# A change to a kernel

A Trainium2 kernel in raw Bass. Each change is traced through the code before it is run; then its result is given, and at the end why.

## The inputs

From the reference program:

~~~python
kernel_name = 'mk_seq_postln_d2_jaxref_r8_c25c16'
~~~

The reference program's inputs, by name, type and shape:

~~~text
L0_attn_x: float32 [8, 256, 128]
L0_attn_Wqkv: float32 [128, 384]
L0_attn_bqkv: float32 [384]
L0_attn_Wproj: float32 [128, 128]
L0_attn_bproj: float32 [128]
L0_ffn_W_exp: float32 [128, 512]
L0_ffn_b_exp: float32 [512]
L0_ffn_up_weights: float32 [9, 256, 2, 2]
L0_ffn_up_bias: float32 [512]
L0_ffn_down_weights: float32 [9, 256, 2, 2]
L0_ffn_W_con: float32 [512, 128]
L0_ffn_b_con: float32 [128]
L0_ffn_down_bias: float32 [128]
L1_attn_Wqa: float32 [128, 64]
L1_attn_Wqb: float32 [64, 128]
L1_attn_Wkva: float32 [128, 32]
L1_attn_Wkvb: float32 [32, 64]
L1_attn_Wout: float32 [128, 128]
L1_attn_bout: float32 [128]
L1_ffn_w_gate: int32 [384, 128]
L1_ffn_w_up: int32 [384, 128]
L1_ffn_w_down: int32 [128, 384]
~~~

## The kernel

This version passes the check below. Parts that the changes do not touch are left out, as marked.

~~~python
import numpy as np
import concourse.bass as bass
from concourse import mybir
from contextlib import ExitStack
NB = 8
T = 256
W = 128
P = 128
H = 16
D = W // H
TOK = NB * T
NT = TOK // P
QT = T // P
HU = 512
HC = HU // P
LOW = 7
HS = 384
SC = HS // P
DEQUANT = float(np.float32(1.0 / 127.0))
QLORA, KVLORA, KVH = 64, 32, 4
FT = 512
NF = TOK // FT
FS = FT // P
EPS = 1e-5
SCALE = float(D) ** -0.5
MASKED = -1e30
BATCHES = 2 * NB
HEADS = BATCHES * H
QUADS = HEADS // 4
STRIPS, GROUPS, STRIP = 4, 4, 32
ROWS, MAXROW = D, STRIP - 1
QK_RING, V_RING, E_RING, S_RING = 4, 3, 4, 3
VCOL, VPAD = 32, 264
FAC = 2 ** (LOW + 1) - 2
LEAD = 14
AT_QK, AT_QKIN, AT_ROPE = -42, -28, -34
AT_MT, AT_V, AT_PV = (-6, 2), 6, (12, 20)
AT_T, AT_ATT, AT_PROJ, AT_LN, AT_XT = 22, 24, 26, 28, 32
AT_UP1, AT_DN1, AT_LN1 = (34, 40, 44), 46, 50
AT_UP0, AT_GELU, AT_DN0, AT_LN0, AT_XT0 = (50, 56, 62, 66), 66, (72, 78), 80, 84
BXU, BXD, TURN, JOIN, BV, XB_AT, WF_AT, LATE = (4, 6), 16, 32, 22, 0, 14, 38, -2
FIRST, FINAL = AT_QK, HEADS + 40
STEPS = range(FIRST, FINAL, 2)
FIRST_AT, EARLY, FILL = (FIRST, FIRST, -14, -12), (None, -8, 0), 8
def batch_at(g, offset, layers=(0, 1)):
    b, rest = divmod(g - offset, H)
    return b if rest == 0 and 0 <= b < BATCHES and b // NB in layers else None
def projected_at(g):
    if g in EARLY:
        return EARLY.index(g)
    b = batch_at(g, AT_QK)
    return b if b is not None and b >= len(EARLY) else None
def loads_of(b):
    return b // QK_RING + (1 if b % QK_RING else 0)
def half_at(g, offsets):
    for t in range(2):
        if (b := batch_at(g, offsets[t])) is not None:
            return 2 * b + t
    return None
def tile_at(g, offset):
    n, rest = divmod(g - offset, 2 * H)
    return n if rest == 0 and 0 <= n < NF else None
def block_kernel(nc, x_nat, x_t, ones, wfirst, bfirst, wqk0, wv0, bqk0, bv0, wproj, bproj, u0, d0, fac_u, fac_d, bfw, bup, bcon, bdown,
                 wqa_t, wqb, wkva_t, wkvb, wout, bout, rope_c, rope_s, wi_all, ident, causal, out):
    F32, I32 = mybir.dt.float32, mybir.dt.int32
    ALU = mybir.AluOpType
    ACT = mybir.ActivationFunctionType
    AX = mybir.AxisListType
    ctx = ExitStack()
    with ctx:
        def sb(name, shape, dt=F32):
            return ctx.enter_context(nc.sbuf_tensor(name, shape, dt))
        def sem(name):
            return ctx.enter_context(nc.semaphore(name))
# ... lines 75 to 109 left out
        id32 = sb("id32", [P, P])
# ... lines 111 to 115 left out
        qk = sb("qk", [P, 2, 2, T])
        ry = sb("ry", [P, 2, T])
        rs = sb("rs", [P, 2, T])
        QK = sb("QK", [P, QK_RING, GROUPS, 2, T])
        V = sb("V", [P, V_RING, 4, VPAD])
        mx = sb("mx", [P, 2, QT, 8])
        mt = sb("mt", [8, 2, T])
        masked_s = sb("masked_s", [P, 2, T + P])
        E = sb("E", [P, E_RING, 4, 2 * T])
        O = sb("O", [P, 2, 2, T])
        rec = sb("rec", [P, 4 * QT * 2, 2])
        at = sb("at", [P, QT, W])
        att = sb("att", [P, T])
        NA, N0, N1 = [{"r": sb(f"r_{k}", [P, n, W]), "stats": sb(f"stats_{k}", [P, n, 6]), "mv": sb(f"mv_{k}", [P, n, 2]),
                       "ve": sb(f"ve_{k}", [P, n]), "nm": sb(f"nm_{k}", [P, n]), "rstd": sb(f"rstd_{k}", [P, n]),
                       "ln": sb(f"ln_{k}", [P, 2, n, W])}
                      for k, n in (("a", QT), ("f", FS), ("g", QT))]
        hid0 = sb("hid0", [P, HC, FT])
        hid1 = sb("hid1", [P, 2, SC, T])
        th = sb("th", [P, 2, T])
        gated = sb("gated", [P, 2, T])
        SM = [ctx.enter_context(nc.psum_tensor(f"SM{i}", [P, 512], F32)) for i in range(S_RING)]
        ST = [ctx.enter_context(nc.psum_tensor(f"ST{i}", [P, 512], F32)) for i in range(S_RING)]
        G = [ctx.enter_context(nc.psum_tensor(f"G{i}", [P, 512], F32)) for i in range(2)]
# ... lines 140 to 142 left out
        bv_ps, filled = sem("bv_ps"), sem("filled")
        idle_ready, first_ps, first_out = sem("idle_ready"), sem("first_ps"), sem("first_out")
        path_ready = [sem(f"path_ready{i}") for i in range(2)]
        mid_ready = sem("mid_ready")
        bx_ps, bx_out, bd_ps, bd_out = sem("bx_ps"), sem("bx_out"), sem("bd_ps"), sem("bd_out")
        up_ready, wup_ps, wup_ready, bhid_ready = sem("up_ready"), sem("wup_ps"), sem("wup_ready"), sem("bhid_ready")
        wl1_ps, wl1_ready, wf_ready = sem("wl1_ps"), sem("wl1_ready"), sem("wf_ready")
        pool_chain, dve_chain, act_chain = sem("pool_chain"), sem("dve_chain"), sem("act_chain")
        A = {n: sem(f"a_{n}") for n in (
            "qk_ps", "qk_out", "y_out", "rotated", "v_ps", "v_ready", "sm_ps", "max_done", "mt_ps", "mt_ready",
            "st_ps", "exp_done", "masked", "pv_ps", "t_ps", "at_ready", "att_ps", "att_ready", "proj_ps",
            "res_done", "var_ready", "ln_ready", "xt_ps", "xt_ready", "xb_ready")}
        F0 = {n: sem(f"f0_{n}") for n in (
            "up_ps", "pre_ready", "hid_ready", "down_ps", "res_done", "var_ready", "ln_ready", "xt_ps", "xt_ready", "xb_ready")}
        F1 = {n: sem(f"f1_{n}") for n in (
            "up_ps", "th_ready", "hid_ready", "down_ps", "res_done", "var_ready", "ln_ready")}
        A["o_ready"] = [sem(f"a_o_ready{t}") for t in range(2)]
        qk_in = [sem(f"qk_in{i}") for i in range(QK_RING)]
        ones_in = [sem(f"ones_in{i}") for i in range(QK_RING)]
        m_in = [sem(f"m_in{i}") for i in range(4)]
        swapped = [sem(f"swapped{i}") for i in range(2)]
        stored = [sem(f"stored{i}") for i in range(2)]
        g_bank = {}
        block = ctx.enter_context(nc.Block())
        def over_partitions(vec):
            return vec.rearrange("(a n) -> a n", a=1).broadcast_to([P, W])
        def layer(b):
            return b // NB
        def place(m):
            b, h = divmod(m, H)
            return b, h // STRIPS, h % STRIPS
        @block.sync
        def _(sp):
# ... lines 176 to 179 left out
            sp.dma_start(xt[:, T:TOK], x_t[:, T:TOK]).then_inc(ld["x"], 16)
            sp.dma_start(id32[:, :], ident).then_inc(ld["id"], 16)
            sp.dma_start(wv_sb[:, :], wv0).then_inc(ld["v"], 16)
            loads = [(ld["up"], facs[0][:, :, :], fac_u), (ld["up"], u_sb[:, :, :], u0),
# ... lines 184 to 199 left out
            for g in STEPS:
# ... lines 201 to 203 left out
                if b is not None:
# ... lines 205 to 210 left out
                    else:
                        sp.wait_ge(A["st_ps"], H * (b - QK_RING + 1))
                    for j in range(STRIPS):
                        sp.dma_start(QK[STRIP * j:STRIP * j + ROWS, b % QK_RING, :, :, :], qk[j:P:STRIPS, b % 2, :, :])\
# ... lines 215 to 229 left out
                if (b := batch_at(g - 2, AT_LN1, (1,))) is not None:
                    i = b - NB
                    sp.wait_ge(F1["ln_ready"], i + 1)
                    sp.dma_start(out[:, i * QT:(i + 1) * QT, :], N1["ln"][:, i % 2, :, :]).then_inc(stored[i % 2], 16)
            for i in range(2):
                sp.wait_ge(stored[i], 16 * NB // 2)
        @block.tensor
        def _(pe):
            claims = []
            def claim(task, semaphore, value):
                if len(claims) >= 2:
                    pe.wait_ge(*claims[-2])
                bank = G[len(claims) % 2]
                claims.append((semaphore, value))
                g_bank[task] = bank
                return bank
            def max_scores(m, c):
                b, r, j = place(m)
                if c == 1:
                    if b == 0 and j == 0:
                        pe.wait_ge(first_out, 2 * (r + 1))
                    elif m % H == 0:
                        pe.wait_ge(qk_in[b % QK_RING], 16 * STRIPS * loads_of(b))
                    if m >= S_RING:
                        pe.wait_ge(A["max_done"], m - S_RING + 1)
# ... lines 255 to 263 left out
            def exp_scores(m, c):
                b, r, j = place(m)
                if c == 0:
# ... lines 267 to 271 left out
                    if m >= S_RING:
                        pe.wait_ge(A["exp_done"], m - S_RING + 1)
                    else:
                        pe.wait_ge(filled, m + FILL - S_RING + 1)
# ... lines 276 to 279 left out
                if c == 1:
                    ins.then_inc(A["st_ps"], 1)
            def filler(m, c):
                j = m % STRIPS
                rows = slice(STRIP * j, STRIP * j + MAXROW)
                if c == 0 and m >= S_RING - FILL:
                    pe.wait_ge(filled, m + FILL - S_RING + 1)
                ins = nc.tensor.matmul(ST[m % S_RING][:, c * T:(c + 1) * T], QK[rows, 0, 0, 1, c * P:(c + 1) * P],
                                       QK[rows, 0, 0, 0, :], start=True, stop=True)
                if c == 1:
                    ins.then_inc(filled, 1)
            def scores(g):
                for long in range(2):
                    for m in (g + LEAD, g + LEAD + 1):
                        if 0 <= m < HEADS:
                            max_scores(m, 1 - long)
                    for m in (g, g + 1):
                        if 0 <= m < HEADS:
                            exp_scores(m, long)
                        elif -FILL <= m < 0:
                            filler(m, long)
# ... lines 301 to 303 left out
            for g in STEPS:
# ... lines 305 to 331 left out
                for r in range(GROUPS):
                    if g == FIRST_AT[r]:
# ... lines 334 to 341 left out
                        ins.then_inc(first_ps, 1)
                if (n := half_at(g, AT_MT)) is not None:
                    bank = claim(("mt", n), A["mt_ready"], n + 1)
                    if n == 0:
                        pe.wait_ge(ld["id"], 16)
                    pe.wait_ge(A["max_done"], 8 * (n + 1))
                    for q in range(QT):
                        ins = nc.tensor.transpose(bank[0:8, q * P:(q + 1) * P], mx[:, n % 2, q, :], id32[:, :])
                    ins.then_inc(A["mt_ps"], 1)
                if (b := batch_at(g, AT_T)) is not None:
                    bank = claim(("t", b), A["at_ready"], b + 1)
                    for t in range(2):
                        pe.wait_ge(A["o_ready"][t], b + 1)
                    for q in range(QT):
                        for t in range(2):
                            ins = nc.tensor.transpose(bank[:, (2 * q + t) * P:(2 * q + t + 1) * P],
                                                      O[:, b % 2, t, q * P:(q + 1) * P], id32[:, :])
                    ins.then_inc(A["t_ps"], 1)
                for c in range(HC):
                    if (n := tile_at(g, AT_UP0[c])) is not None:
                        bank = claim(("up0", n, c), F0["pre_ready"], HC * n + c + 1)
                        if c == 0:
                            pe.wait_ge(A["xt_ready"], 2 * (n + 1))
                            if n == 0:
                                pe.wait_ge(wup_ready, 1)
                        nc.tensor.matmul(bank[:, :], wup[:, c * P:(c + 1) * P], xt[:, n * FT:(n + 1) * FT],
                                         start=True, stop=True).then_inc(F0["up_ps"], 1)
                for c in range(SC):
# ... lines 370 to 380 left out
                for half_tile in range(2):
                    if (n := tile_at(g, AT_DN0[half_tile])) is not None:
# ... lines 383 to 392 left out
                        ins.then_inc(F0["down_ps"], 1)
                if (b := batch_at(g, AT_DN1, (1,))) is not None:
                    i = b - NB
                    bank = claim(("dn1", i), F1["res_done"], i + 1)
                    pe.wait_ge(F1["hid_ready"], SC * (i + 1))
                    for q in range(QT):
                        for c in range(SC):
                            ins = nc.tensor.matmul(bank[:, q * W:(q + 1) * W], hid1[:, i % 2, c, q * P:(q + 1) * P],
                                                   wf[:, 2, c * W:(c + 1) * W], start=(c == 0), stop=(c == SC - 1))
                    ins.then_inc(F1["down_ps"], 1)
                if (b := batch_at(g, AT_ATT)) is not None:
                    bank = claim(("att", b), A["att_ready"], b + 1)
                    pe.wait_ge(A["at_ready"], b + 1)
                    for q in range(QT):
                        ins = nc.tensor.transpose(bank[:, q * P:(q + 1) * P], at[:, q, :], id32[:, :])
                    ins.then_inc(A["att_ps"], 1)
                if (b := batch_at(g, AT_PROJ)) is not None:
                    bank = claim(("proj", b), A["res_done"], b + 1)
                    pe.wait_ge(A["att_ready"], b + 1)
                    if b == 0:
                        pe.wait_ge(ld["bv"], 32)
                    elif b == NB:
                        pe.wait_ge(ld["next"], 64)
                    for q in range(QT):
                        ins = nc.tensor.matmul(bank[:, q * P:(q + 1) * P], att[:, q * P:(q + 1) * P],
                                               (wproj_sb if layer(b) == 0 else wout_sb)[:, :], start=True, stop=True)
                    ins.then_inc(A["proj_ps"], 1)
                if (b := batch_at(g, AT_XT)) is not None:
                    bank = claim(("xt", b), A["xt_ready"], b + 1)
# ... lines 422 to 424 left out
                    ins.then_inc(A["xt_ps"], 1)
                if (n := tile_at(g, AT_XT0)) is not None:
                    bank = claim(("xt0", n), F0["xt_ready"], n + 1)
                    pe.wait_ge(F0["ln_ready"], n + 1)
                    for s in range(FS):
                        ins = nc.tensor.transpose(bank[:, s * P:(s + 1) * P], N0["ln"][:, n % 2, s, :], id32[:, :])
                    ins.then_inc(F0["xt_ps"], 1)
                if (n := half_at(g, AT_PV)) is not None:
                    b, t = divmod(n, 2)
                    bank = claim(("pv", n), A["o_ready"][t], b + 1)
                    if layer(b) == 0:
                        pe.wait_ge(A["exp_done"], 8 * (n + 1))
                    else:
                        pe.wait_ge(A["masked"], 4 * (n - 2 * NB + 1))
                    if t == 0:
                        pe.wait_ge(A["v_ready"], b + 1)
                    for e in range(2):
                        for k in range(QT):
                            q0 = k * P if layer(b) == 1 else 0
                            for j in range(STRIPS):
                                col = VPAD * 2 * k + 256 * e + VCOL * (STRIPS * t + j)
                                values = V[:, b % V_RING, :, :].rearrange("p x c -> p (x c)")[:, col:col + VCOL]
                                ins = nc.tensor.matmul(bank[VCOL * j:VCOL * (j + 1), q0:T], values,
                                                       E[:, (2 * n + e) % E_RING, j, k * T:(k + 1) * T - q0],
                                                       start=(e == 0 and k == 0), stop=(e == 1 and k == QT - 1))
                    ins.then_inc(A["pv_ps"], 1)
                if g == BV:
                    bank = claim("bv", bproj_ready, 1)
                    pe.wait_ge(bv_ready, 1)
                    pe.wait_ge(ld["bv"], 32)
                    nc.tensor.matmul(bank[:, 0:W], bv_all[:, :], wproj_sb[:, :], start=True, stop=True).then_inc(bv_ps, 1)
                if g == JOIN:
                    bank = claim("join", wl1_ready, 1)
                    pe.wait_ge(ld["l1"], 64)
                    nc.tensor.matmul(bank[:, 0:W], wqa_sb[:, :], wqb_sb[:, :], start=True, stop=True)
                    nc.tensor.matmul(bank[:, W:3 * W], wkva_sb[:, :], wkvb_sb[:, :], start=True, stop=True).then_inc(wl1_ps, 1)
                for i in range(2):
                    if g == BXU[i]:
# ... lines 463 to 483 left out
        def _(act):
# ... lines 485 to 488 left out
            for g in STEPS:
                for m in (g, g + 1):
                    if 0 <= m < HEADS:
                        a, j = divmod(m, 4)
                        b = m // H
                        act.wait_ge(A["st_ps"], m + 1)
                        if a >= E_RING:
                            act.wait_ge(A["pv_ps"], (a - E_RING) // 2 + 1)
                        n = 2 * T if layer(b) == 0 else T + P
                        act.activation(E[:, a % E_RING, j, 0:n], ST[m % S_RING][:, 0:n], ACT.Exp, scale=SCALE)\
                            .then_inc(A["exp_done"], 1)
                if (n := half_at(g, AT_MT)) is not None:
                    act.wait_ge(A["mt_ps"], n + 1)
                    if n >= 2:
                        act.wait_ge(m_in[(n - 2) % 4], 16 * ((n - 2) // 4 + 1))
                    act.activation(mt[:, n % 2, :], g_bank["mt", n][0:8, 0:T], ACT.Copy).then_inc(A["mt_ready"], 1)
                for c in range(SC):
                    if (b := batch_at(g, AT_UP1[c], (1,))) is not None:
                        i = SC * (b - NB) + c
                        act.wait_ge(F1["up_ps"], i + 1)
                        if i >= 2:
                            act.wait_ge(F1["hid_ready"], i - 1)
                        act.activation(th[:, i % 2, :], g_bank["up1", b - NB, c][:, 0:T], ACT.Tanh, scale=0.5)\
                            .then_inc(F1["th_ready"], 1)
                if (b := batch_at(g, AT_ATT)) is not None:
                    act.wait_ge(A["att_ps"], b + 1)
                    if b:
                        act.wait_ge(A["proj_ps"], b)
                    act.activation(att[:, :], g_bank["att", b][:, 0:T], ACT.Copy).then_inc(A["att_ready"], 1)
                if (b := batch_at(g, AT_XT)) is not None:
                    act.wait_ge(A["xt_ps"], b + 1)
                    x0 = (b % NB) * T
                    act.activation(xt[:, x0:x0 + T], g_bank["xt", b][:, 0:T], ACT.Copy).then_inc(A["xt_ready"], 1)
                if (n := tile_at(g, AT_XT0)) is not None:
                    act.wait_ge(F0["xt_ps"], n + 1)
                    act.activation(xt[:, n * FT:(n + 1) * FT], g_bank["xt0", n][:, :], ACT.Copy).then_inc(F0["xt_ready"], 1)
                for r in range(GROUPS):
                    if g == FIRST_AT[r]:
# ... lines 527 to 532 left out
                if (b := projected_at(g)) is not None:
                    act.wait_ge(A["qk_ps"], b)
                    if layer(b) == 0:
                        if b >= 3:
                            act.wait_ge(qk_in[(b - 2) % QK_RING], 16 * STRIPS * loads_of(b - 2))
                        elif b == 1:
                            act.wait_ge(ld["qk"], 32)
# ... lines 540 to 542 left out
                    else:
                        if b > NB:
                            act.wait_ge(A["rotated"], b - NB)
                        act.activation(ry[:, :, :], g_bank["qk", b][:, :].rearrange("p (s t) -> p s t", s=2), ACT.Copy)\
                            .then_inc(A["y_out"], 1)
                if (b := batch_at(g, AT_V)) is not None:
                    act.wait_ge(A["v_ps"], b + 1)
                    if b >= V_RING:
                        act.wait_ge(A["pv_ps"], 2 * (b - V_RING + 1))
                    elif b == 0:
                        act.wait_ge(v_clean, 3)
                    values = V[:, b % V_RING, :, 0:256].rearrange("p x (s c) -> p x s c", c=VCOL)[:, :, :, 0:D]
                    act.activation(values, g_bank["v", b][:, 0:T].rearrange("p (x s d) -> p x s d", x=4, d=D), ACT.Copy)\
                        .then_inc(A["v_ready"], 1)
                if (n := half_at(g, AT_PV)) is not None:
                    b, t = divmod(n, 2)
                    if t == 0:
                        act.wait_ge(A["pv_ps"], n + 1)
                        if b >= 2:
                            act.wait_ge(A["t_ps"], b - 1)
                        act.activation(O[:, b % 2, t, :], g_bank["pv", n][:, 0:T], ACT.Copy).then_inc(A["o_ready"][t], 1)
                if (n := tile_at(g, AT_GELU)) is not None:
                    act.wait_ge(F0["pre_ready"], HC * (n + 1))
                    act.activation(hid0[:, :, :], hid0[:, :, :], ACT.Gelu).then_inc(F0["hid_ready"], 1)
                if g == JOIN:
                    act.wait_ge(wl1_ps, 1)
                    act.activation(wl1[:, :, :], g_bank["join"][:, 0:3 * W].rearrange("p (s w) -> p s w", s=3), ACT.Copy)\
                        .then_inc(wl1_ready, 1)
                for i in range(2):
                    if g == BXU[i]:
                        act.wait_ge(bx_ps, i + 1)
                        act.activation(up[0][:, 2 * i:2 * i + 2, :],
                                       g_bank["bxu", i][:, 0:2 * (W + 1)].rearrange("p (c w) -> p c w", c=2), ACT.Copy).then_inc(bx_out, 1)
                if g == BXD:
                    act.wait_ge(bd_ps, 1)
                    act.activation(down[:, :, :], g_bank["bxd"][:, :].rearrange("p (c w) -> p c w", c=HC), ACT.Copy).then_inc(bd_out, 1)
                if g == TURN:
                    act.wait_ge(wup_ps, 1)
                    act.activation(wup[:, :], g_bank["turn"][:, :], ACT.Copy).then_inc(wup_ready, 1)
        @block.vector
        def _(dve):
            links = [0]
            def link(ins):
                links[0] += 1
                ins.then_inc(dve_chain, 1)
                dve.wait_ge(dve_chain, links[0])
            def statistics(N, first, n, var_ready):
                for s in range(first, first + n):
                    ins = nc.vector.bn_stats(N["stats"][:, s, :], N["r"][:, s, :])
                link(ins)
                for s in range(first, first + n):
                    ins = nc.vector.bn_aggr(N["mv"][:, s, :], N["stats"][:, s, :])
                ins.then_inc(var_ready, 1)
            nc.vector.memset(idle[:, :], 0.0).then_inc(idle_ready, 1)
            nc.vector.memset(V[:, :, :, :], 0.0).then_inc(v_clean, 1)
            dve.wait_ge(v_clean, 1)
            for e in range(2):
# ... lines 600 to 603 left out
            for g in STEPS:
                for m in (g + LEAD, g + LEAD + 1):
# ... lines 606 to 617 left out
                    else:
                        if m == NB * H:
                            dve.wait_ge(ld["rope"], 48)
                        if m >= NB * H + 2:
                            dve.wait_ge(A["max_done"], m - 1)
                        for q, lo, hi in ((1, 0, T), (0, T, T + P)):
                            ins = nc.vector.tensor_tensor_reduce(
                                out=masked_s[:, m % 2, lo:hi], in0=bank[:, lo:hi], in1=mask_sb[:, T + lo - hi:T], scale=-1.0,
                                scalar=3.0e38, op0=ALU.add, op1=ALU.min, accum_out=mx[:, n % 2, q, i:i + 1])
                    ins.then_inc(A["max_done"], 1)
                if (b := batch_at(g, AT_PV[1])) is not None:
                    dve.wait_ge(A["pv_ps"], 2 * (b + 1))
                    if b >= 2:
                        dve.wait_ge(A["t_ps"], b - 1)
                    nc.vector.tensor_copy(O[:, b % 2, 1, :], g_bank["pv", 2 * b + 1][:, 0:T]).then_inc(A["o_ready"][1], 1)
                if (b := batch_at(g, AT_T)) is not None:
                    dve.wait_ge(A["t_ps"], b + 1)
                    found = g_bank["t", b][:, :].rearrange("p (x c) -> p x c", c=VCOL)
                    link(nc.vector.reciprocal(rec[:, :, :], found[:, :, 2 * D:2 * D + 2]))
                    if b:
                        dve.wait_ge(A["att_ps"], b)
                    nc.vector.tensor_tensor(at[:, :, :].rearrange("p q (x e d) -> p (q x) e d", e=2, d=D),
                                            found[:, :, 0:2 * D].rearrange("p x (e d) -> p x e d", d=D),
                                            rec[:, :, :].unsqueeze(3).broadcast_to([P, 16, 2, D]), ALU.mult).then_inc(A["at_ready"], 1)
                for c in range(HC):
                    if (n := tile_at(g, AT_UP0[c])) is not None:
                        if n == 0 and c == 0:
                            dve.wait_ge(bhid_ready, 1)
                        if n and c == 0:
                            dve.wait_ge(F0["down_ps"], 2 * n)
                        dve.wait_ge(F0["up_ps"], HC * n + c + 1)
                        nc.vector.tensor_scalar(hid0[:, c, :], g_bank["up0", n, c][:, :], bhid[:, c:c + 1], None, ALU.add)\
                            .then_inc(F0["pre_ready"], 1)
                for c in range(SC):
# ... lines 652 to 675 left out
                if (b := batch_at(g, AT_DN1, (1,))) is not None:
# ... lines 677 to 681 left out
                    nc.vector.tensor_tensor(N1["r"][:, :, :], g_bank["dn1", i][:, 0:T].rearrange("p (q w) -> p q w", q=QT),
                                            xb[:, QT * i:QT * (i + 1), :], ALU.add).then_inc(F1["res_done"], 1)
                    dve.wait_ge(F1["res_done"], i + 1)
                    statistics(N1, 0, QT, F1["var_ready"])
                if (b := batch_at(g, AT_PROJ)) is not None:
                    dve.wait_ge(A["proj_ps"], b + 1)
                    if b == 0:
                        dve.wait_ge(xb0_ready, 1)
                    if layer(b) == 1 and b % 2 == 0:
                        dve.wait_ge(F0["xb_ready"], (b - NB) // 2 + 1)
                    if b:
                        dve.wait_ge(A["ln_ready"], b)
                    x0 = QT * (b % NB)
                    nc.vector.tensor_tensor(NA["r"][:, :, :], g_bank["proj", b][:, 0:T].rearrange("p (q w) -> p q w", q=QT),
                                            xb[:, x0:x0 + QT, :], ALU.add).then_inc(A["res_done"], 1)
                    dve.wait_ge(A["res_done"], b + 1)
                    statistics(NA, 0, QT, A["var_ready"])
                if g == BV - 2:
                    dve.wait_ge(ld["id"], 16)
                    dve.wait_ge(ld["bvc"], 16)
                    nc.vector.tensor_scalar(bv_all[:, :], id32[:, :], 0.0, bv_sb[:, 0:1], ALU.mult, ALU.add).then_inc(bv_ready, 1)
                if g == BV:
                    dve.wait_ge(bv_ps, 1)
                    nc.vector.tensor_tensor(bproj_sb[:, :], g_bank["bv"][:, 0:W], bproj_sb[:, :], ALU.add).then_inc(bproj_ready, 1)
        @block.gpsimd
        def _(pool):
            links = [0]
            def link(ins):
                links[0] += 1
                ins.then_inc(pool_chain, 1)
                pool.wait_ge(pool_chain, links[0])
            def normalise(N, n, parity, ln_ready):
                nc.gpsimd.tensor_scalar(N["nm"][:, :], N["mv"][:, :, 0], -1.0, 0.0, ALU.mult, ALU.add)
                link(nc.gpsimd.tensor_scalar(N["ve"][:, :], N["mv"][:, :, 1], 1.0, EPS, ALU.mult, ALU.add))
                link(nc.gpsimd.tensor_tensor(N["rstd"][:, :], N["ve"][:, :], half[:, 0:n], ALU.pow))
                for s in range(n):
                    ins = nc.gpsimd.tensor_scalar(N["ln"][:, parity, s, :], N["r"][:, s, :], N["nm"][:, s:s + 1],
                                                  N["rstd"][:, s:s + 1], ALU.add, ALU.mult)
                ins.then_inc(ln_ready, 1)
# ... lines 721 to 733 left out
            def mix(src, dst, c, stage, n, done):
                def weight(i, chunks=slice(0, HC)):
                    w = bfw_sb[:, c, stage, i, chunks].unsqueeze(2)
                    return w.broadcast_to([P, w.shape[1], n])
                nc.gpsimd.tensor_tensor(own[:, :, 0:n], src, weight(0), ALU.mult)
                pairs = (slice(0, HC, 2), slice(1, HC, 2)) if stage == 0 else (slice(0, 2), slice(2, HC))
                for here, there in (pairs, pairs[::-1]):
                    ins = nc.gpsimd.tensor_tensor(other[:, here, 0:n], src[:, there], weight(1, here), ALU.mult)
                link(ins)
                ins = nc.gpsimd.tensor_tensor(dst, own[:, :, 0:n], other[:, :, 0:n], ALU.add)
                ins.then_inc(done, 1)
            nc.gpsimd.memset(half[:, :], -0.5).then_inc(half_ready, 1)
            for i in range(1, QK_RING):
                nc.gpsimd.memset(QK[:, i, :, :, :], 0.0).then_inc(zeros_ready, 1)
            for g in STEPS:
                if NB * H <= g - 4 < HEADS and g % 4 == 0:
                    a = g // 4 - 1
                    pool.wait_ge(A["exp_done"], 4 * (a + 1))
                    for c in (0, T):
                        e = E[:, a % E_RING, :, c:c + P]
                        nc.gpsimd.affine_select(out=e, in_=e, pattern=[[0, 4], [1, P]], compare_op=ALU.is_ge,
                                                fill=0.0, base=0, channel_multiplier=-1).then_inc(A["masked"], 1)
                if (b := batch_at(g, AT_ROPE, (1,))) is not None:
                    if b == NB:
                        pool.wait_ge(ld["rope"], 48)
                    i = b - NB
                    pool.wait_ge(swapped[b % 2], 32 * (i // 2 + 1))
                    pool.wait_ge(qk_in[(b - 2) % QK_RING], 16 * STRIPS * loads_of(b - 2))
                    nc.gpsimd.tensor_tensor(ry[:, :, :], ry[:, :, :], ropec_sb[:, :, :], ALU.mult)
                    link(nc.gpsimd.tensor_tensor(rs[:, :, :], rs[:, :, :], ropes_sb[:, :, :], ALU.mult))
                    nc.gpsimd.tensor_tensor(qk[:, b % 2, :, :], ry[:, :, :], rs[:, :, :], ALU.add).then_inc(A["rotated"], 1)
                if (b := batch_at(g, AT_LN)) is not None:
                    if b == 0:
                        pool.wait_ge(half_ready, 1)
                    pool.wait_ge(A["var_ready"], b + 1)
                    if b >= 2:
                        pool.wait_ge(A["xt_ps"], b - 1)
                    normalise(NA, QT, b % 2, A["ln_ready"])
                    pool.wait_ge(A["ln_ready"], b + 1)
                    dst, src = xb[:, QT * (b % NB):QT * (b % NB + 1), :], NA["ln"][:, b % 2, :, :]
                    if layer(b) == 0:
                        if b == 0:
                            pool.wait_ge(bnext_ready, 1)
                        nc.gpsimd.tensor_tensor(dst, src, bcon_sb[:, :].unsqueeze(1).broadcast_to([P, QT, W]), ALU.add)\
                            .then_inc(A["xb_ready"], 1)
                    else:
                        nc.gpsimd.tensor_scalar(dst, src, 1.0, 0.0, ALU.mult, ALU.add).then_inc(A["xb_ready"], 1)
                if (n := tile_at(g, AT_LN0)) is not None:
                    pool.wait_ge(F0["var_ready"], 2 * (n + 1))
                    if n >= 2:
                        pool.wait_ge(F0["xt_ps"], n - 1)
                    normalise(N0, FS, n % 2, F0["ln_ready"])
                    pool.wait_ge(F0["ln_ready"], n + 1)
                    nc.gpsimd.tensor_tensor(xb[:, FS * n:FS * (n + 1), :], N0["ln"][:, n % 2, :, :],
                                            bout_sb[:, :].unsqueeze(1).broadcast_to([P, FS, W]), ALU.add).then_inc(F0["xb_ready"], 1)
                if (b := batch_at(g, AT_LN1, (1,))) is not None:
                    i = b - NB
                    pool.wait_ge(F1["var_ready"], i + 1)
                    if i >= 2:
                        pool.wait_ge(stored[i % 2], 16 * (i // 2))
                    normalise(N1, QT, i % 2, F1["ln_ready"])
                if g == BXU[0] - 2:
                    pool.wait_ge(ld["up"], 32)
                    paths(0)
                if g == XB_AT:
                    pool.wait_ge(ld["xb"], 16)
                    pool.wait_ge(bproj_ready, 1)
                    nc.gpsimd.tensor_tensor(xb[:, :, :], xb[:, :, :], bproj_sb[:, :].unsqueeze(1).broadcast_to([P, NT, W]), ALU.add)\
                        .then_inc(xb0_ready, 1)
                    pool.wait_ge(ld["next"], 64)
                    nc.gpsimd.tensor_tensor(bcon_sb[:, :], bcon_sb[:, :], bdown_sb[:, :], ALU.add).then_inc(bnext_ready, 1)
                if g == BXD - 4:
                    pool.wait_ge(ld["bf"], 64)
                    paths(1)
                    mix(d_sb[:, :, :], up[1][:, :, 0:W], 1, 1, W, mid_ready)
                    pool.wait_ge(mid_ready, 1)
                    mix(up[1][:, :, 0:W], d_sb[:, :, :], 1, 0, W, mid_ready)
                if g == BXD + 2:
                    pool.wait_ge(mid_ready, 2)
                    pool.wait_ge(bx_out, 2)
                    mix(up[0][:, :, :], up[1][:, :, :], 0, 0, W + 1, up_ready)
                    pool.wait_ge(up_ready, 1)
                    mix(up[1][:, :, :], up[0][:, :, :], 0, 1, W + 1, up_ready)
                    pool.wait_ge(up_ready, 2)
                    nc.gpsimd.tensor_tensor(bhid[:, :], up[0][:, :, W], bup_sb[:, :], ALU.add).then_inc(bhid_ready, 1)
                if g == WF_AT:
                    pool.wait_ge(ld["gate"], 16)
                    for j, scale in ((slice(0, 2), 1.0), (slice(2, 3), 0.5)):
                        nc.gpsimd.tensor_scalar(wf[:, j, :], wi[:, j, :], scale * DEQUANT, 0.0, ALU.mult, ALU.add)\
                            .then_inc(wf_ready, 1)
def _features():
    d, h = np.meshgrid(np.concatenate([np.arange(0, D, 2), np.arange(1, D, 2)]), np.arange(H), indexing="ij")
    return d.ravel(), h.ravel()
def _value_order():
    e, s, j, d = (x.ravel() for x in np.meshgrid(np.arange(2), np.arange(2), np.arange(STRIPS), np.arange(D), indexing="ij"))
    s2, j2, e2, d2 = (x.ravel() for x in np.meshgrid(np.arange(2), np.arange(STRIPS), np.arange(2), np.arange(D), indexing="ij"))
    return (8 * s + 4 * e + j, d), (8 * s2 + 4 * e2 + j2) * D + d2
def _constants():
    d, _ = _features()
    inv = (1.0 / np.float32(10000.0) ** (np.arange(0, D, 2, dtype=np.float32) / np.float32(D))).astype(np.float32)
    freqs = np.outer(np.arange(T, dtype=np.float32), inv).astype(np.float32)
    c = np.cos(freqs).astype(np.float32).T[d // 2]
    s = np.sin(freqs).astype(np.float32).T[d // 2] * np.where(d % 2 == 0, -1.0, 1.0).astype(np.float32)[:, None]
    i = np.arange(P)
    later = np.where(i[None, :] > i[:, None], np.float32(MASKED), np.float32(0.0))
    return {
        "ones": np.ones((STRIPS, GROUPS, T), np.float32),
        "rope_c": np.stack([c, c], 1), "rope_s": np.stack([s, s], 1),
        "ident": np.eye(P, dtype=np.float32), "causal": np.concatenate([np.zeros_like(later), later], 1).astype(np.float32),
    }
# ... lines 844 to 856 left out
def _pair_layout(up_weights, down_weights):
    f = np.arange(HU)
    out = np.empty((HU, 2, 2, 2), np.float32)
    for i in range(2):
        s = LOW + i
        k, j = (f >> (s + 1) << s) + f % (1 << s), f >> s & 1
        out[:, 0, i, 0], out[:, 0, i, 1] = up_weights[s, k, j, j], up_weights[s, k, j, 1 - j]
        out[:, 1, i, 0], out[:, 1, i, 1] = down_weights[s, k, j, j], down_weights[s, k, 1 - j, j]
    return out.reshape(HC, P, 2, 2, 2).transpose(1, 2, 3, 4, 0)
# ... lines 866 to 904 left out
_ORDER = ["x_nat", "x_t", "ones", "wfirst", "bfirst", "wqk0", "wv0", "bqk0", "bv0", "wproj", "bproj", "u0", "d0", "fac_u", "fac_d", "bfw", "bup", "bcon",
          "bdown", "wqa_t", "wqb", "wkva_t", "wkvb", "wout", "bout", "rope_c", "rope_s", "wi_all", "ident", "causal"]
def kernel(**inputs):
    import concourse.bacc as bacc
    from concourse.bass_utils import run_bass_kernel_spmd
    arrays = _arrays({k: np.asarray(v) for k, v in inputs.items()})
    arrays = {k: np.ascontiguousarray(arrays[k]) for k in _ORDER}
    nc = bacc.Bacc("TRN2", target_bir_lowering=False, num_devices=1)
    args = [nc.dram_tensor(k, v.shape, mybir.dt.from_np(v.dtype), kind="ExternalInput").ap() for k, v in arrays.items()]
    out = nc.dram_tensor("out", (P, NT, W), mybir.dt.float32, kind="ExternalOutput").ap()
    block_kernel(nc, *args, out)
    res = run_bass_kernel_spmd(nc, [arrays], core_ids=[0]).results[0]["out"]
    return res.transpose(1, 0, 2).reshape(NB, T, W)
~~~

## The check

Each version is built for the chip and then run in the instruction-level simulator with its race detector on. The run must end, and the outputs must be finite and agree with the reference within bounds. A version can fail by a data race, a semaphore race, a deadlock, NaN or inf, wrong values, a read of memory that it has not written, or a refusal by the build. The simulator fills memory that was never written with NaN and refuses most reads of bytes that still belong to an earlier tile.

## Change 1, to the kernel above

~~~diff
--- before.py
+++ after.py
@@ -30,13 +30,13 @@
 STRIPS, GROUPS, STRIP = 4, 4, 32
 ROWS, MAXROW = D, STRIP - 1
 QK_RING, V_RING, E_RING, S_RING = 4, 3, 4, 3
-VCOL, VPAD = 32, 264
+VCOL, VPAD, BLOCK = 32, 264, 32
 FAC = 2 ** (LOW + 1) - 2
 LEAD = 14
 AT_QK, AT_QKIN, AT_ROPE = -42, -28, -34
 AT_MT, AT_V, AT_PV = (-6, 2), 6, (12, 20)
-AT_T, AT_ATT, AT_PROJ, AT_LN, AT_XT = 22, 24, 26, 28, 32
-AT_UP1, AT_DN1, AT_LN1 = (34, 40, 44), 46, 50
+AT_NORM, AT_ATT, AT_PROJ, AT_LN, AT_XT = 22, 24, 26, 28, 32
+AT_UP1, AT_DN1, AT_LN1 = (34, 40, 44), 46, 56
 AT_UP0, AT_GELU, AT_DN0, AT_LN0, AT_XT0 = (50, 56, 62, 66), 66, (72, 78), 80, 84
 BXU, BXD, TURN, JOIN, BV, XB_AT, WF_AT, LATE = (4, 6), 16, 32, 22, 0, 14, 38, -2
 FIRST, FINAL = AT_QK, HEADS + 40
@@ -122,9 +122,9 @@
         mt = sb("mt", [8, 2, T])
         masked_s = sb("masked_s", [P, 2, T + P])
         E = sb("E", [P, E_RING, 4, 2 * T])
-        O = sb("O", [P, 2, 2, T])
-        rec = sb("rec", [P, 4 * QT * 2, 2])
-        at = sb("at", [P, QT, W])
+        turned = sb("turned", [P, 2, T])
+        rec = sb("rec", [P, 2 * T // BLOCK, 2])
+        at = sb("at", [P, 2, T // BLOCK, 2 * D])
         att = sb("att", [P, T])
         NA, N0, N1 = [{"r": sb(f"r_{k}", [P, n, W]), "stats": sb(f"stats_{k}", [P, n, 6]), "mv": sb(f"mv_{k}", [P, n, 2]),
                        "ve": sb(f"ve_{k}", [P, n]), "nm": sb(f"nm_{k}", [P, n]), "rstd": sb(f"rstd_{k}", [P, n]),
@@ -150,13 +150,12 @@
         pool_chain, dve_chain, act_chain = sem("pool_chain"), sem("dve_chain"), sem("act_chain")
         A = {n: sem(f"a_{n}") for n in (
             "qk_ps", "qk_out", "y_out", "rotated", "v_ps", "v_ready", "sm_ps", "max_done", "mt_ps", "mt_ready",
-            "st_ps", "exp_done", "masked", "pv_ps", "t_ps", "at_ready", "att_ps", "att_ready", "proj_ps",
+            "st_ps", "exp_done", "masked", "pv_ps", "turned", "rec_ready", "at_ready", "att_ready", "proj_ps",
             "res_done", "var_ready", "ln_ready", "xt_ps", "xt_ready", "xb_ready")}
         F0 = {n: sem(f"f0_{n}") for n in (
             "up_ps", "pre_ready", "hid_ready", "down_ps", "res_done", "var_ready", "ln_ready", "xt_ps", "xt_ready", "xb_ready")}
         F1 = {n: sem(f"f1_{n}") for n in (
             "up_ps", "th_ready", "hid_ready", "down_ps", "res_done", "var_ready", "ln_ready")}
-        A["o_ready"] = [sem(f"a_o_ready{t}") for t in range(2)]
         qk_in = [sem(f"qk_in{i}") for i in range(QK_RING)]
         ones_in = [sem(f"ones_in{i}") for i in range(QK_RING)]
         m_in = [sem(f"m_in{i}") for i in range(4)]
@@ -348,15 +347,6 @@
                     for q in range(QT):
                         ins = nc.tensor.transpose(bank[0:8, q * P:(q + 1) * P], mx[:, n % 2, q, :], id32[:, :])
                     ins.then_inc(A["mt_ps"], 1)
-                if (b := batch_at(g, AT_T)) is not None:
-                    bank = claim(("t", b), A["at_ready"], b + 1)
-                    for t in range(2):
-                        pe.wait_ge(A["o_ready"][t], b + 1)
-                    for q in range(QT):
-                        for t in range(2):
-                            ins = nc.tensor.transpose(bank[:, (2 * q + t) * P:(2 * q + t + 1) * P],
-                                                      O[:, b % 2, t, q * P:(q + 1) * P], id32[:, :])
-                    ins.then_inc(A["t_ps"], 1)
                 for c in range(HC):
                     if (n := tile_at(g, AT_UP0[c])) is not None:
                         bank = claim(("up0", n, c), F0["pre_ready"], HC * n + c + 1)
@@ -400,12 +390,6 @@
                             ins = nc.tensor.matmul(bank[:, q * W:(q + 1) * W], hid1[:, i % 2, c, q * P:(q + 1) * P],
                                                    wf[:, 2, c * W:(c + 1) * W], start=(c == 0), stop=(c == SC - 1))
                     ins.then_inc(F1["down_ps"], 1)
-                if (b := batch_at(g, AT_ATT)) is not None:
-                    bank = claim(("att", b), A["att_ready"], b + 1)
-                    pe.wait_ge(A["at_ready"], b + 1)
-                    for q in range(QT):
-                        ins = nc.tensor.transpose(bank[:, q * P:(q + 1) * P], at[:, q, :], id32[:, :])
-                    ins.then_inc(A["att_ps"], 1)
                 if (b := batch_at(g, AT_PROJ)) is not None:
                     bank = claim(("proj", b), A["res_done"], b + 1)
                     pe.wait_ge(A["att_ready"], b + 1)
@@ -431,7 +415,7 @@
                     ins.then_inc(F0["xt_ps"], 1)
                 if (n := half_at(g, AT_PV)) is not None:
                     b, t = divmod(n, 2)
-                    bank = claim(("pv", n), A["o_ready"][t], b + 1)
+                    bank = claim(("pv", n), A["turned"], n + 1)
                     if layer(b) == 0:
                         pe.wait_ge(A["exp_done"], 8 * (n + 1))
                     else:
@@ -510,11 +494,6 @@
                             act.wait_ge(F1["hid_ready"], i - 1)
                         act.activation(th[:, i % 2, :], g_bank["up1", b - NB, c][:, 0:T], ACT.Tanh, scale=0.5)\
                             .then_inc(F1["th_ready"], 1)
-                if (b := batch_at(g, AT_ATT)) is not None:
-                    act.wait_ge(A["att_ps"], b + 1)
-                    if b:
-                        act.wait_ge(A["proj_ps"], b)
-                    act.activation(att[:, :], g_bank["att", b][:, 0:T], ACT.Copy).then_inc(A["att_ready"], 1)
                 if (b := batch_at(g, AT_XT)) is not None:
                     act.wait_ge(A["xt_ps"], b + 1)
                     x0 = (b % NB) * T
@@ -554,13 +533,6 @@
                     values = V[:, b % V_RING, :, 0:256].rearrange("p x (s c) -> p x s c", c=VCOL)[:, :, :, 0:D]
                     act.activation(values, g_bank["v", b][:, 0:T].rearrange("p (x s d) -> p x s d", x=4, d=D), ACT.Copy)\
                         .then_inc(A["v_ready"], 1)
-                if (n := half_at(g, AT_PV)) is not None:
-                    b, t = divmod(n, 2)
-                    if t == 0:
-                        act.wait_ge(A["pv_ps"], n + 1)
-                        if b >= 2:
-                            act.wait_ge(A["t_ps"], b - 1)
-                        act.activation(O[:, b % 2, t, :], g_bank["pv", n][:, 0:T], ACT.Copy).then_inc(A["o_ready"][t], 1)
                 if (n := tile_at(g, AT_GELU)) is not None:
                     act.wait_ge(F0["pre_ready"], HC * (n + 1))
                     act.activation(hid0[:, :, :], hid0[:, :, :], ACT.Gelu).then_inc(F0["hid_ready"], 1)
@@ -625,20 +597,24 @@
                                 out=masked_s[:, m % 2, lo:hi], in0=bank[:, lo:hi], in1=mask_sb[:, T + lo - hi:T], scale=-1.0,
                                 scalar=3.0e38, op0=ALU.add, op1=ALU.min, accum_out=mx[:, n % 2, q, i:i + 1])
                     ins.then_inc(A["max_done"], 1)
-                if (b := batch_at(g, AT_PV[1])) is not None:
-                    dve.wait_ge(A["pv_ps"], 2 * (b + 1))
-                    if b >= 2:
-                        dve.wait_ge(A["t_ps"], b - 1)
-                    nc.vector.tensor_copy(O[:, b % 2, 1, :], g_bank["pv", 2 * b + 1][:, 0:T]).then_inc(A["o_ready"][1], 1)
-                if (b := batch_at(g, AT_T)) is not None:
-                    dve.wait_ge(A["t_ps"], b + 1)
-                    found = g_bank["t", b][:, :].rearrange("p (x c) -> p x c", c=VCOL)
-                    link(nc.vector.reciprocal(rec[:, :, :], found[:, :, 2 * D:2 * D + 2]))
+                if (n := half_at(g, AT_PV)) is not None:
+                    b, t = divmod(n, 2)
+                    dve.wait_ge(A["pv_ps"], n + 1)
                     if b:
-                        dve.wait_ge(A["att_ps"], b)
-                    nc.vector.tensor_tensor(at[:, :, :].rearrange("p q (x e d) -> p (q x) e d", e=2, d=D),
-                                            found[:, :, 0:2 * D].rearrange("p x (e d) -> p x e d", d=D),
-                                            rec[:, :, :].unsqueeze(3).broadcast_to([P, 16, 2, D]), ALU.mult).then_inc(A["at_ready"], 1)
+                        dve.wait_ge(A["at_ready"], b)
+                    nc.vector.transpose(turned[:, t, :], g_bank["pv", n][:, 0:T]).then_inc(A["turned"], 1)
+                if (b := batch_at(g, AT_NORM)) is not None:
+                    dve.wait_ge(A["turned"], 2 * (b + 1))
+                    if b:
+                        dve.wait_ge(A["at_ready"], b)
+                    found = turned[:, :, :].rearrange("p t (x c) -> p (t x) c", c=BLOCK)
+                    nc.vector.reciprocal(rec[:, :, :], found[:, :, 2 * D:2 * D + 2]).then_inc(A["rec_ready"], 1)
+                if (b := batch_at(g, AT_ATT)) is not None:
+                    dve.wait_ge(A["at_ready"], b + 1)
+                    if b:
+                        dve.wait_ge(A["proj_ps"], b)
+                    nc.vector.transpose(att[:, :].rearrange("p (x t c) -> p x t c", t=2, c=2 * D), at[:, :, :, :].rearrange("p t x c -> p x t c"))\
+                        .then_inc(A["att_ready"], 1)
                 for c in range(HC):
                     if (n := tile_at(g, AT_UP0[c])) is not None:
                         if n == 0 and c == 0:
@@ -753,6 +729,15 @@
                         e = E[:, a % E_RING, :, c:c + P]
                         nc.gpsimd.affine_select(out=e, in_=e, pattern=[[0, 4], [1, P]], compare_op=ALU.is_ge,
                                                 fill=0.0, base=0, channel_multiplier=-1).then_inc(A["masked"], 1)
+                if (b := batch_at(g, AT_NORM)) is not None:
+                    pool.wait_ge(A["rec_ready"], b + 1)
+                    if b:
+                        pool.wait_ge(A["att_ready"], b)
+                    found = turned[:, :, :].rearrange("p t (x c) -> p (t x) c", c=BLOCK)
+                    nc.gpsimd.tensor_tensor(at[:, :, :, :].rearrange("p t x (e d) -> p (t x) e d", d=D),
+                                            found[:, :, 0:2 * D].rearrange("p x (e d) -> p x e d", d=D),
+                                            rec[:, :, :].unsqueeze(3).broadcast_to([P, 2 * T // BLOCK, 2, D]), ALU.mult)\
+                        .then_inc(A["at_ready"], 1)
                 if (b := batch_at(g, AT_ROPE, (1,))) is not None:
                     if b == NB:
                         pool.wait_ge(ld["rope"], 48)
@@ -826,7 +811,7 @@
     return d.ravel(), h.ravel()
 def _value_order():
     e, s, j, d = (x.ravel() for x in np.meshgrid(np.arange(2), np.arange(2), np.arange(STRIPS), np.arange(D), indexing="ij"))
-    s2, j2, e2, d2 = (x.ravel() for x in np.meshgrid(np.arange(2), np.arange(STRIPS), np.arange(2), np.arange(D), indexing="ij"))
+    j2, s2, e2, d2 = (x.ravel() for x in np.meshgrid(np.arange(STRIPS), np.arange(2), np.arange(2), np.arange(D), indexing="ij"))
     return (8 * s + 4 * e + j, d), (8 * s2 + 4 * e2 + j2) * D + d2
 def _constants():
     d, _ = _features()
~~~

### Trace

1. The diff, hunk by hunk.
- Constants: `BLOCK` = 32 is added, `AT_T` becomes `AT_NORM` (22), and `AT_LN1` goes from 50 to 56. `FINAL` keeps its line.
- Buffers: `O` goes, `turned` [P, 2, 256] arrives, `rec` is [P, 16, 2], and `at` is [P, 2, 8, 16].
- Semaphores: `t_ps`, `att_ps` and the `o_ready` pair go; `turned` and `rec_ready` arrive.
- Tensor engine: the "t" and "att" transposes and their bank claims go; the "pv" claim is released by `A["turned"], n + 1`.
- Scalar engine: the copies into `att` and `O[..., 0, :]` go.
- Vector engine: block transpose of the PV bank into `turned`, reciprocal into `rec`, block transpose of `at` into `att`.
- GpSimd: the multiply into `at` at `AT_NORM`.
- `_value_order`: the second index runs (j, s, e, d).

2. Does the block transpose give the right layout? The PV bank has partition 32j + c and column token, c from 0 to 31. The Trainium skill's VectorE page says the engine transposes separate 32×32 blocks. So `turned[32j+q, t, 32x+c]` holds column c for token 32x+q. Values are c = 0..15 (`2 * D`), and c = 16, 17 are the two denominators that `found[:, :, 2 * D:2 * D + 2]` takes. (t x) has 2·8 = 16 entries, equal to `2 * T // BLOCK` = 16. The shapes close.

3. The second transpose reads `at` as (x, t, c): 8·2·16 = 256 columns, each x being one 32-wide block of t·16 + c. The result is `att[32j + 16t + c, 32x + q]`. With c = 8e + d the feature order is j, t, e, d, which is the new `j2, s2, e2, d2` and still names head 8·s2 + 4·e2 + j2. How `_arrays` uses that order is left out; the two printed sides agree.

4. Operand legality. The first transpose reads PSUM on the Vector engine and writes fp32 to SBUF, which is allowed. The multiply on GpSimd has `turned`, `rec` and `at`, all in SBUF, so its ban on PSUM is respected. The multi-dimension pattern of the second transpose has 128 partitions and 256 elements, both multiples of 32; whether the builder takes a strided 4-D source there, the Trainium skill does not say. That remains a small doubt about a refusal. Space falls: `O` was 4 KiB per partition, `turned` is 2 KiB.

5. Are `turned`, `rec` and `at` ordered? For b = 0: the Vector engine waits `pv_ps` 1 at g = 12 and 2 at g = 20, raising `turned` to 1 and 2. At g = 22 it waits `turned` >= 2, so the same-engine read after write is covered by a semaphore. `rec_ready` becomes 1, and GpSimd waits for it before reading both buffers.
- For b = 1, at g = 28, `dve.wait_ge(A["at_ready"], b)` needs 1, so the reads of `turned` by GpSimd have ended; the reciprocal ended earlier, as `at_ready` follows `rec_ready`.
- `rec` is rewritten at g = 38 after the same wait.
- `at` is rewritten after `att_ready` >= 1, and `att` after `proj_ps` >= 1.
- The same waits hold for b = 7 and b = 15 with larger counts. Each counter has one incrementing engine in order. These close.

6. Is the PSUM bank released properly? `claim(("pv", n), A["turned"], n + 1)`: n = 0 at g = 12, n = 1 at 20, n = 2 at 28, so increments come in n order, and the second claim after it waits for the transpose that reads the bank. The removed claims shift bank parity, but `g_bank` carries the bank and `claims[-2]` always names its last user. No conflict follows.

7. Does the new Vector → GpSimd → Vector loop lock? At g = 22 + 16b GpSimd waits for a reciprocal of the same step, and at 24 + 16b the Vector engine waits for `at_ready`. GpSimd's earlier waits in steps up to 22 + 16b are for work of the same or earlier steps: for instance `AT_LN` at 28 needs `var_ready` from 26, and the `mix` at 18 needs `bx_out` from 4 and 6. None needs Vector work after 24 + 16b. No cycle there.

8. The removed waits. ACT's `proj_ps` wait before overwriting `att` moved to the Vector engine. The `t_ps` waits protected `O`, which is gone. `att_ps` protected `at`, now covered by `att_ready`. No printed line still uses `t_ps`, `att_ps`, `o_ready` or `AT_T`.

9. `AT_LN1` = 56, run by hand. `batch_at` gives b when g − 56 = 16b. The layer-1 batches are b = 8..15.
- First trip, b = 8: g = 184, i = 0; the store's `batch_at(g - 2, AT_LN1, (1,))` fires at g = 186.
- Middle trip, b = 12: g = 248, store at 250.
- b = 14: g = 280, store at 282, i = 6.
- Last, b = 15: g = 56 + 240 = 296, store at 298.

HEADS = 16·16 = 256, so `FINAL` = 256 + 40 = 296, and `STEPS = range(FIRST, FINAL, 2)` stops at 294. Neither 296 nor 298 is ever visited.

10. Does something else perform that trip? `normalise(N1, ...)` is printed only under this condition, and so is the `out` store. With the old 50 the last trips were 290 and 292, both inside. Now i = 7 is neither normalised nor stored.

11. What does the end of the program wait for? `sp.wait_ge(stored[i], 16 * NB // 2)` asks for 64 in each. `stored[0]` receives i = 0, 2, 4, 6: 4·16 = 64. `stored[1]` receives i = 1, 3, 5: 3·16 = 48. The sync engine waits for 64 with no increment left in any stream, so it waits for ever.

12. Do other places of the later `AT_LN1` fail sooner? GpSimd at i >= 2 waits `stored[i % 2]` >= 16·(i // 2), for i = 2 the store of i = 0 at g = 186 against its own step 216, so it is met. The reuse guard of `N1["r"]` lies in lines left out; a batch's normalisation at 56 + 16b precedes the next batch's residual at 62 + 16b, so a wait there on `ln_ready` can be met.

13. Forecast. The hang is certain on any schedule: one counter reaches 48 where 64 is required. The possible refusal of the 4-D transpose would come earlier but has no printed rule behind it; the new buffers' races close by the waits of step 5. The missing final trip should stop the run before outputs are compared.

Verdict before the run: it deadlocks (chance of passing: 3 in 100).

### Result

The version deadlocked.

~~~text
DeadlockException: Deadlock detected!
simulate(): machine quiescent with 5 timeline(s) still parked — deadlock:
  Core 0: SP is stuck at I-6274 (UnconditionalBranch, just after kernel.py:232): stored1 (Sem203) is 48 and must be >= 64. Everything found on this core that adds to it has run; SP I-283 (DMACopy, kernel.py:232) is the last in program order.
  Core 0: PE is stuck at I-6282 (EventSemaphore, just after kernel.py:390): barrier_Pool_Activation_PE_DVE_SP_release (Sem97) is 0 and must be >= 1. PL I-6289 (EventSemaphore) would add 4, but comes 1 instruction after I-6288, where PL is stuck.
  Core 0: ACT is stuck at I-6280 (EventSemaphore, just after kernel.py:495): barrier_Pool_Activation_PE_DVE_SP_release (Sem97) is 0 and must be >= 1. PL I-6289 (EventSemaphore) would add 4, but comes 1 instruction after I-6288, where PL is stuck.
  Core 0: DVE is stuck at I-6284 (EventSemaphore, just after kernel.py:566): barrier_Pool_Activation_PE_DVE_SP_release (Sem97) is 0 and must be >= 1. PL I-6289 (EventSemaphore) would add 4, but comes 1 instruction after I-6288, where PL is stuck.
  Core 0: PL is stuck at I-6288 (EventSemaphore, just after kernel.py:694): barrier_Pool_Activation_PE_DVE_SP_gather (Sem96) is 3 and must be >= 4. SP I-6285 (Drain, just after kernel.py:232) would add 1, but comes 1 instruction after I-6274, where SP is stuck.
~~~

## Trying a fix

Steps 9 to 11 found it: `stored1` at 48, not 64, is the store of i = 7, due at g = 298 behind an `AT_LN1` trip at 296, past `STEPS`. The four barrier lines follow. `FINAL` must admit 298, which keeps `AT_LN1` = 56.

~~~diff
--- before.py
+++ after.py
@@ -40,5 +40,5 @@
 AT_UP0, AT_GELU, AT_DN0, AT_LN0, AT_XT0 = (50, 56, 62, 66), 66, (72, 78), 80, 84
 BXU, BXD, TURN, JOIN, BV, XB_AT, WF_AT, LATE = (4, 6), 16, 32, 22, 0, 14, 38, -2
-FIRST, FINAL = AT_QK, HEADS + 40
+FIRST, FINAL = AT_QK, HEADS + 44
 STEPS = range(FIRST, FINAL, 2)
 FIRST_AT, EARLY, FILL = (FIRST, FIRST, -14, -12), (None, -8, 0), 8
~~~

`FINAL` = 300 makes 298 the last step, so GpSimd normalises i = 7 at 296 and its store brings `stored1` to 64. The printed guards bound the batch, tile and score indices, so the two extra steps start no other printed work. The run had reached its end, so earlier waits hold. Values were never compared: the 4-D transpose and the new feature order, which the left-out `_arrays` likely follows, remain the risk. Chance of passing: 90 in 100.

The patched version passed the check.

The run confirms that the final normalisation and store were missing, and that with them the outputs agree with the reference; the patched version was not run on a chip. The patch cures the fault and gives up no part of the change. The remark on `_arrays` guessed at left-out lines. `AT_LN1` = 52 would also fit the old range, at the cost of part of the change.

## Why change 1 failed

The rule comes from the code: a trip runs only if its step lies in `STEPS`, and a wait needs as many increments as it counts. Before the change, `AT_LN1` = 50 put the last normalisation and store at 290 and 292, inside the range. A chip would hang too (not run): no stream holds another increment, and the Trainium skill's page on hangs names unsatisfiable semaphore waits as a cause.

The trace in hindsight. The forecast was right. Steps 9 and 11 decided it.

Step 8 is false in part. "The `t_ps` waits protected `O`" holds for two of three: `dve.wait_ge(A["t_ps"], b + 1)` guarded the read of the transposed bank. What it says of `att_ps` and `at` holds for one of two: ACT's wait for `b + 1` guarded its bank read. Both reads were removed, so nothing is left unguarded.

Step 4's doubt over the 4-D source is settled: the program was built and simulated. Step 3 rested on the left-out `_arrays`; the patched version keeps that layout and its outputs passed. Step 12 rested on the left-out guard of `N1["r"]`; the patched version ran to its end, so no wait there locks.

To carry over. When a stage offset in a step-scheduled kernel is raised, compute the step of its last batch, and of any trip keyed to it such as the store at `g - 2`, and compare both with the last value of the step range. Then count the increments that remain against the final wait.
